# A change to a kernel

A Trainium2 kernel in raw Bass. Each change is traced through the code before it is run; then its result is given, and at the end why.

## The inputs

From the reference program:

~~~python
kernel_name = 'mk_gnn_preln_d4_gnn_r8_8dee88'
~~~

The reference program's inputs, by name, type and shape:

~~~text
x: float32 [12500, 128]
src: int32 [200000]
dst: int32 [200000]
edge_attr_128: float32 [200000, 128]
edge_weight: float32 [200000]
L0_gnn_u: float32 [1, 16]
L0_gnn_W1: float32 [272, 1024]
L0_gnn_b1: float32 [1024]
L0_gnn_W2: float32 [1024, 128]
L0_gnn_b2: float32 [128]
L1_gnn_w: float32 [128, 128]
L1_gnn_w_r: float32 [128, 128]
L1_gnn_att_w: float32 [384]
L1_gnn_loop_w: float32 [128, 128]
L2_gnn_W_src: float32 [128, 128]
L2_gnn_b_src: float32 [128]
L2_gnn_W_dst: float32 [128, 128]
L2_gnn_b_dst: float32 [128]
L3_gnn_batch_ptr: int32 [9]
L3_gnn_W_rel: float32 [128, 128]
L3_gnn_b_rel: float32 [128]
L3_gnn_W_root: float32 [128, 128]
L3_gnn_gamma: float32 [128]
L3_gnn_beta: float32 [128]
~~~

## The kernel

This version passes the check below. Parts that the changes do not touch are left out, as marked.

~~~python
import concourse.bass as bass
from concourse import mybir
from contextlib import ExitStack
F32 = mybir.dt.float32
I32 = mybir.dt.int32
U32 = mybir.dt.uint32
BF16 = mybir.dt.bfloat16
ALU = mybir.AluOpType
ACT = mybir.ActivationFunctionType
AX = mybir.AxisListType.X
D = 128
BE = 512
TP = 80
UN = 6
TW = 132
CT = 13
CE = CT * 128
# ... lines 18 to 20 left out
def gnn(nc, x, src, dst, ea, ew, u, W1, b1, W2, b2, w, w_r, att, loop_w, Ws, bs, Wd, bd_,
        Wrel, brel, Wroot, gamma, beta, out):
    NN, NE = x.shape[0], src.shape[0]
    NBF = (NE - 4 * TP) // BE
    NR = NBF + 1
    NW = (NN + 127) // 128
    NG = (NN + 511) // 512
# ... lines 28 to 33 left out
    NCK = (NE + CE - 1) // CE
    NL = NE - (NCK - 1) * CE
    NBT = (NL + 3 * NW + BE - 1) // BE
    NBP = 4 * (NCK - 1) + NBT
# ... lines 38 to 44 stand in the diff
    t1d = dram("t1d", (NP, TW))
# ... lines 46 to 56 stand in the diff
        return top.enter_context(nc.sbuf_tensor(name, shape, dt))
    NC = max(NN + 132, 12632)
# ... lines 59 to 65 stand in the diff
    GS = sb("GS", [128, UN, 4, TW])
    XR = sb("XR", [128, max(UN * BE, 4 * NPC, 5 * NBQ, 2 * NR * 4)])
# ... lines 68 to 70 left out
    ID = sb("ID", [128, 128])
# ... lines 72 to 75 left out
    IOB = sb("IOB", [128, 128], BF16)
    IP = sb("IP", [128, 1])
# ... lines 78 to 82 left out
    GF = GS[:].rearrange("p s r f -> p (s r f)")
    PS = top.enter_context(nc.psum_tensor("PS", [128, 8, 512], F32))
# ... lines 85 to 94 left out
        def sem(self, name):
            if name not in self.s:
                nsem[0] += 1
                self.s[name] = nc.alloc_semaphore(name=f"{name}_{nsem[0]}")
            return self.s[name]
        def on(self, eng):
            def add(f):
                self.q[eng].append(f)
                return f
            return add
        def tile(self, shape, dt=F32, name="w"):
            self.nt += 1
            nsem[0] += 1
            return self.ctx.enter_context(nc.sbuf_tensor(f"{name}{nsem[0]}", shape, dt))
# ... lines 109 to 120 left out
    def chain(e, sem):
        n = [0]
        def link(ins):
            n[0] += 1
            ins.then_inc(sem, 1)
            e.wait_ge(sem, n[0])
        return link
    def ranges(e, part, col, n, top_=None):
        return nc.values_load_multi_w_load_instructions(
            RNG[32 * part:32 * part + 1, bass.ds(col, n)], engines=[e.engine], min_val=0, max_val=top_ or NN + 1,
# ... lines 131 to 138 stand in the diff
            e.iota(IO[:], [[1, 128]], base=0, channel_multiplier=0, allow_small_or_imprecise_dtypes=True)
            e.iota(IP[:], [[0, 1]], base=0, channel_multiplier=1, allow_small_or_imprecise_dtypes=True)
            e.memset(ONE[:], 1.0)
            link(e.memset(ID[:], 0.0))
            link(e.affine_select(out=ID[:], in_=ID[:], compare_op=ALU.not_equal, fill=1.0, base=0,
# ... lines 144 to 160 stand in the diff
            e.tensor_copy(IDB[:], ID[:])
            e.tensor_copy(ONB[:], ONE[:])
            e.tensor_copy(IOB[:], IO[:]).then_inc(c, 1)
            e.wait_ge(c, 1)
        p.run()
    def turn_rows(p, ready, pairs):
        tr, cp = p.sem("tr"), p.sem("cp")
# ... lines 168 to 178 left out
        def _(e):
            for k, (f, t, ci, r) in enumerate(jobs):
                c0, n = chunks[ci]
                e.wait_ge(tr, k + 1)
                o = t.rearrange("p (b r) -> p b r", r=4)[:, c0:c0 + n, r]
                e.tensor_copy(o, PS[:, k % 8, 0:n]).then_inc(cp, 1)
            e.wait_ge(cp, len(jobs))
# ... lines 186 to 191 left out
        ld, st, dv, rs = (p.sem(n) for n in ("ld", "st", "dv", "rs"))
# ... lines 193 to 226 left out
        def _(e):
            e.wait_ge(dv, 3)
            for ci, (c0, n) in enumerate(chunks):
                e.dma_start(rngd[c0:c0 + n, :], rg[0:n, ci, :]).then_inc(st, 16)
            e.wait_ge(st, 16 * NCH)
            e.dma_start(RNG[0:1, 0:2 * NR], rngd.rearrange("(o r) t -> o (r t)", o=1)).then_inc(rs, 16)
            e.wait_ge(rs, 16)
        turn_rows(p, (dv, 3), [(fl[2], keys)] + [(fl[i], t) for i, t in full])
    B0 = AREA[:, NC:2 * NC]
    _o = [0]
    def take(n, dt=F32):
# ... lines 238 to 245 stand in the diff
    LISTEND = _o[0]
# ... lines 247 to 252 left out
    YT = AREA[:, 2 * NC + 5300:3 * NC]
# ... lines 254 to 261 left out
        def _(e):
            e.tensor_copy(IDX, SF).then_inc(p.sem("ix"), 1)
            e.wait_ge(p.sem("ix"), 1)
# ... lines 265 to 275 left out
        ld, lw, pz, dv, mm, tp, cp, st, wp = (p.sem(k) for k in ("ld", "lw", "pz", "dv", "mm", "tp", "cp", "st", "wp"))
# ... lines 277 to 373 left out
    def p_rank():
# ... lines 375 to 392 left out
        LOWF = p.tile([128, 128])
        oh, tt, rk, ga, gs, sm, sl, dv, g, lb, st = (p.sem(k) for k in (
            "oh", "tt", "rk", "ga", "gs", "sm", "sl", "dv", "g", "lb", "st"))
        sets = [list(range(c, min(n, c + k5))) for c in range(0, n, k5)]
        @p.on("gpsimd")
        def _(e):
            e.memset(MSK, 1.0).then_inc(g, 1)
            e.memset(LOWF[:], 1.0).then_inc(g, 1)
            e.wait_ge(g, 2)
            e.memset(MSK.rearrange("p (c a) -> p c a", a=98)[:, :, 0], 0.0)
            e.affine_select(out=LOWF[:], in_=LOWF[:], compare_op=ALU.is_gt, fill=0.0, base=0,
                            pattern=[[1, 128]], channel_multiplier=-1).then_inc(g, 1)
        @p.on("sync")
        def _(e):
            e.wait_ge(gs, 5 * len(sets))
            e.dma_start(nid.rearrange("(o k) -> o k", o=1), NGA[0:1, :]).then_inc(st, 16)
            e.wait_ge(dc, 1)
            e.dma_start(dgd.rearrange("(w n) -> w n", n=128), DT_[0:98, :]).then_inc(st, 16)
            e.wait_ge(st, 32)
# ... lines 412 to 515 left out
        def _(e):
# ... lines 517 to 554 left out
# ... lines 555 to 560 stand in the diff
        LOWF, IOX = p.tile([128, 128]), p.tile([128, NBQ])
# ... lines 562 to 569 stand in the diff
            e.dma_start(NGR[0:n], nid.rearrange("(c a) -> c a", a=98)).then_inc(ld, 16)
        @p.on("gpsimd")
        def _(e):
            e.memset(LOWF[:], 1.0).then_inc(g, 1)
            e.wait_ge(g, 1)
            e.affine_select(out=LOWF[:], in_=LOWF[:], compare_op=ALU.is_gt, fill=0.0, base=0,
                            pattern=[[1, 128]], channel_multiplier=-1).then_inc(g, 1)
            e.iota(IOX[:], [[1, NBQ]], base=0, channel_multiplier=0, allow_small_or_imprecise_dtypes=True).then_inc(g, 1)
        @p.on("vector")
        def _(e):
# ... lines 580 to 585 left out
# ... lines 586 to 598 stand in the diff
            e.nop().then_inc(mm, 1)
            e.wait_ge(mm, 4)
# ... lines 601 to 605 left out
            link(e.tensor_tensor(DR[0][0:99], DT[0:99], d3[0:99, 0, :], ALU.subtract))
# ... lines 607 to 613 stand in the diff
                m = min(512, NBQ - q)
# ... lines 615 to 635 left out
        def _(e):
            e.wait_ge(ld, 16)
            e.wait_ge(g, 3)
            e.matmul(PS[:, 4, 0:98], ONE[0:n, :], NGR[0:n], start=True, stop=True).then_inc(mm, 1)
            e.matmul(PS[0:n, 5, 0:98], LOWF[0:n, 0:n], NGR[0:n], start=True, stop=True).then_inc(mm, 1)
# ... lines 641 to 646 stand in the diff
                m = min(512, NBQ - q)
                i = e.matmul(PS[:, 6 + q // 512, 0:m], ONB[0:98, :], WG[0:98, q:q + m], start=True, stop=True)
            i.then_inc(mm, 1)
# ... lines 650 to 652 left out
    def p_perm():
        p = Phase()
        n = NCK
        y0 = NPC + 4
# ... lines 657 to 667 left out
        h6, py, ph, og, mp, mg, ev, io, eg, kb = (p.sem(k) for k in ("h6", "py", "ph", "og", "mp", "mg", "ev", "io", "eg", "kb"))
        @p.on("gpsimd")
        def _(e):
            e.iota(KI6, [[1, 16], [0, 6]], base=0, channel_multiplier=0, allow_small_or_imprecise_dtypes=True).then_inc(kb, 1)
            e.iota(IOG, [[1, 512]], base=0, channel_multiplier=0, allow_small_or_imprecise_dtypes=True).then_inc(io, 1)
# ... lines 673 to 731 left out
    def p_post():
        p = Phase()
# ... lines 734 to 741 stand in the diff
        RT = [X0[:, 3 * k4 + 1024 * i:3 * k4 + 1024 * i + 1024].bitcast(BF16).rearrange("c (j r k) -> c j r k", j=4, r=4)
# ... lines 743 to 763 stand in the diff
                            dgd[0:512 * (NG - 1)].rearrange("(g p j) -> p g j", p=128, j=4)).then_inc(do, 16)
            e.dma_start(DOUT[0:m, 4 * (NG - 1):4 * NG],
                        dgd[512 * (NG - 1):512 * (NG - 1) + 4 * m].rearrange("(p j) -> p j", j=4)).then_inc(do, 16)
            e.wait_ge(dv, 4)
# ... lines 768 to 774 stand in the diff
                e.dma_start(rowspd[i].rearrange("(c k) -> c k", c=n), RT[i][0:n].rearrange("c j r k -> c (j r k)")).then_inc(st, 16)
            e.wait_ge(st, 96)
            e.wait_ge(do, 32 if NG > 1 else 16)
        @p.on("vector")
        def _(e):
# ... lines 780 to 786 left out
            link(e.tensor_scalar(LOI, KJ, 7, None, ALU.arith_shift_right))
# ... lines 788 to 809 stand in the diff
# ... lines 810 to 832 left out
    def batches(e, nb, step, un=UN):
# ... lines 834 to 839 left out
    def unit_ranges(e, nb, part, un=UN):
# ... lines 841 to 849 left out
    def edge_pass(p, nb, tail, width, part, keys, feats, ready, rstep, ACC, count=False, srel=False):
        acc, mmd, oh, bd, dv, kx = (p.sem(n) for n in ("acc", "mmd", "oh", "bd", "dv", "kx"))
# ... lines 852 to 860 left out
        def sel(e, s, kl):
            return e.tensor_tensor(SEL[s % 3], IO[:, 0:width].unsqueeze(1).to_broadcast([128, 4, width]),
                                   kl.unsqueeze(2).to_broadcast([128, 4, width]), ALU.is_equal)
# ... lines 864 to 999 left out
    def load_ea(p, bd, off=2):
        ready = [p.sem(f"ea{s}") for s in range(UN)]
# ... lines 1002 to 1019 left out
    def gather(p, bd, table, idx, wide):
        ready = [p.sem(f"g{s}") for s in range(UN)]
        @p.on("gpsimd")
        def _(e):
            for b in range(NR):
# ... lines 1025 to 1028 left out
                for r in range(4):
                    c = 4 * b + r
                    e.indirect_dma_start(GS[0:m, s, r, 0:wide], None, table,
                                         bass.IndirectOffsetOnAxis(ap=idx[0:m, c:c + 1].bitcast(U32), axis=0)
                                         ).then_inc(ready[s], 16)
            for s in range(UN):
                e.wait_ge(ready[s], 64 * (NIT + (s == 0)))
# ... lines 1036 to 1051 stand in the diff
                e.wait_ge(ready[s], 16 * ((nb - 1 - s) // GRING + 1))
        return ready
    def p_l0():
# ... lines 1055 to 1070 stand in the diff
        n = grows[g]
        return ap[512 * g:512 * g + 4 * n, :].rearrange("(p j) f -> p (j f)", j=4)
    def jp(ap, g):
        return ap[:, 512 * g:512 * g + 4 * grows[g]].rearrange("f (p j) -> f j p", j=4)
# ... lines 1075 to 1114 left out
    def l0_nodes(p):
# ... lines 1116 to 1127 left out
        WW = p.tile([128, 128])
# ... lines 1129 to 1134 stand in the diff
        t0, c0, ph, hd, py, pb = (p.sem(k) for k in ("t0", "c0", "ph", "hd", "py", "pb"))
        t1, c1, t2, c2, pre, prd = (p.sem(k) for k in ("t1", "c1", "t2", "c2", "pre", "prd"))
        @p.on("sync")
        def _(e):
# ... lines 1139 to 1163 left out
            e.dma_start(DIN[0:n, 4 * (NG - 1):4 * NG],
                        degd[512 * (NG - 1):512 * (NG - 1) + 4 * n].rearrange("(p j) -> p j", j=4)).then_inc(dd, 16)
            e.wait_ge(dd, 48 if NG > 1 else 32)
            for i in range(4):
# ... lines 1168 to 1179 stand in the diff
            e.wait_ge(ed, 1)
# ... lines 1181 to 1216 left out
            def turn1(g):
# ... lines 1218 to 1225 left out
                if g:
                    e.wait_ge(c2, g)
# ... lines 1228 to 1238 stand in the diff
        @p.on("scalar")
# ... lines 1240 to 1276 left out
        def _(e):
# ... lines 1278 to 1293 left out
            def tail(g):
                n = grows[g]
                e.wait_ge(t1, g + 1)
# ... lines 1297 to 1306 stand in the diff
            e.tensor_copy(V12[:], PS[:, 6, 8:10])
# ... lines 1308 to 1312 left out
            for g in range(NG):
                if g + 1 < NG:
# ... lines 1315 to 1331 stand in the diff
        c = p.sem("c")
        @p.on("gpsimd")
        def _(e):
            e.memset(R[32:33, :], M0).then_inc(p.sem("mi"), 1)
            e.memset(R[64:65, :], 0.0).then_inc(p.sem("mi"), 1)
            e.wait_ge(p.sem("mi"), 2)
        @p.on("vector")
        def _(e):
            link = chain(e, c)
            v = RNG[0:1, 0:2 * NR].rearrange("o (b t) -> o b t", t=2)
# ... lines 1342 to 1348 stand in the diff
            link(e.tensor_tensor(T[:], T[:], Q[1][:], ALU.subtract))
# ... lines 1350 to 1352 left out
        T, Q = p.tile([8, NK]), [p.tile([8, NK], BF16) for _ in range(3)]
# ... lines 1354 to 1366 stand in the diff
        bd = p.sem("bd")
# ... lines 1368 to 1376 left out
        au, ac, acs, aw, kx = (p.sem(k) for k in ("au", "ac", "acs", "aw", "kx"))
# ... lines 1378 to 1484 left out
        def need(e, sem, b, back=0, more=0):
# ... lines 1486 to 1715 left out
        def _(e):
            for t, d in zip(raw, specs):
                e.dma_start(t[:], d).then_inc(wl, 16)
            for t, d in zip(rw, rows):
                e.dma_start(t[:], d.rearrange("(o f) -> o f", o=1)).then_inc(wl, 16)
# ... lines 1721 to 1732 left out
        def _(e):
            for k, t in enumerate(done + rep):
                e.wait_ge(wt, k + 1)
                e.tensor_copy(t[:], PS[:, 7, 0:128]).then_inc(wc, 1)
        return raw, done, rw, rep, wc, n
    def nodes(p, xin, hin, xout, turned, mm, evac, combine, finish, souts, ready, norm="act", side=None):
        xl, gl = [p.sem(f"xl{i}") for i in range(3)], [p.sem(f"gl{i}") for i in range(3)]
        tp_, tc, pmm, ev, cb, fi = (p.sem(k) for k in ("tp", "tc", "pmm", "ev", "cb", "fi"))
        nr = Norm(p, "q")
        st = [[p.sem(f"st{a}_{i}") for i in range(3)] for a in range(len(souts) + 1)]
# ... lines 1743 to 1868 left out
        raw, wt_, _, _, wc, nw = weights(p, [w, w_r])
# ... lines 1870 to 1878 left out
        ll, wp, wq, dv, rin, rdn = (p.sem(k) for k in ("ll", "wp", "wq", "dv", "rin", "rdn"))
# ... lines 1880 to 1895 left out
        def _(e):
            e.wait_ge(ll, 16)
            e.wait_ge(wc, nw)
            e.matmul(PS[:, 7, 0:128], raw[0][:], LW[:], start=True, stop=True).then_inc(wp, 1)
        @p.on("scalar")
        def _(e):
            e.wait_ge(rin, 1)
            e.activation(TMP[:], TMP[:], ACT.Sqrt).then_inc(rdn, 1)
# ... lines 1904 to 1961 left out
        nodes(p, x1d, t1d, x2d, True, mm, evac, combine, finish, [(t3d, T3O, t3s), (t2d, TO, None)], (wq, 1), side=(side, t3s))
        p.run()
    KQ = XR[:, 0:4 * NBQ]
    GP = XR[:, 4 * NBQ:5 * NBQ].bitcast(I32)
# ... lines 1966 to 1995 stand in the diff
                e.transpose(PS[0:NITQ, k % 8, 0:128], kv[:, k // 4, k % 4, :], ID[:]).then_inc(tp, 1)
        @p.on("scalar")
        def _(e):
            for k in range(4 * UN):
                e.wait_ge(tp, k + 1)
                e.activation(RT[:, k // 4, k % 4, :], PS[0:NITQ, k % 8, 0:128], ACT.Copy).then_inc(cp, 1)
            e.wait_ge(cp, 4 * UN)
# ... lines 2003 to 2012 left out
    def past(e, sem, b, back, each=1):
        n = b + 1 - back
        if not isinstance(n, int) or n > 0:
            e.wait_ge(sem, n * each)
# ... lines 2017 to 2026 left out
        OUT = [GF[:, 512 * s:512 * s + 512] for s in range(UN)]
# ... lines 2028 to 2031 left out
        ra, rb, kb, oh, gm, ev, rz = (p.sem(k) for k in ("ra", "rb", "kb", "oh", "gm", "ev", "rz"))
        st = [p.sem(f"st{s}") for s in range(UN)]
# ... lines 2034 to 2043 left out
            def step(b, s, it):
                e.wait_ge(ev, b + 1)
                e.dma_start(xv[bass.ds(b, 1)].rearrange("b p k -> (b p) k"), OUT[s]).then_inc(st[s], 16)
# ... lines 2047 to 2088 left out
            def step(b, s, it):
                e.wait_ge(kb, b + 1)
                past(e, gm, b, 3)
                e.tensor_scalar(OHT[s % 3], PS[:, s % 3, :], IP[:, 0:1], None, ALU.is_equal).then_inc(oh, 1)
# ... lines 2093 to 2133 left out
    UP = 8
    def produce_p(table):
        p = Phase()
        A0 = [0]
        def area(n):
            A0[0] += n
            return AREA[:, A0[0] - n:A0[0]]
# ... lines 2141 to 2147 stand in the diff
        K2F, PC, SP_ = area(128), area(1), area(NCK)
        FL, TY, TZ = p.tile([1, 1], I32), p.tile([1, 1]), p.tile([128, 1])
        zero = TZ[:, 0:1].to_broadcast([128, 128])
        tl, rl = [p.sem(f"tl{i}") for i in range(2)], [p.sem(f"rl{i}") for i in range(2)]
# ... lines 2152 to 2158 stand in the diff
            e.wait_ge(fl, 2)
# ... lines 2160 to 2174 left out
        def split(e, i, sem_, n0, out_):
# ... lines 2176 to 2181 left out
            e.tensor_tensor(TS[i], TS[i], out_[:, 1, :], ALU.subtract).then_inc(sem_, 1)
# ... lines 2183 to 2192 stand in the diff
                    e.wait_ge(st[s], 16 * ((NBP - 1 - s) // UP + 1))
# ... lines 2194 to 2229 left out
        def _(e):
            f = flag(e)
            with e.If(f <= 128):
# ... lines 2233 to 2239 left out
                load(1, 1)
# ... lines 2241 to 2247 stand in the diff
                        e.wait_ge(kb, b + 3)
# ... lines 2249 to 2253 left out
        def _(e):
# ... lines 2255 to 2268 left out
            with e.If(f <= 128):
                def step(b, s, it):
# ... lines 2271 to 2282 stand in the diff
                def unit(b, wv, n):
                    e.wait_ge(kb, n)
                    e.wait_ge(pq, n + b)
                    e.tensor_scalar(OHT[0], PS[:, 0, :], PC[:, 0:1], None, ALU.is_equal).then_inc(oh, 1)
# ... lines 2287 to 2293 stand in the diff
        def _(e):
# ... lines 2295 to 2336 left out
    def sum_pass(p, nb, inq, keys, ready, ACC, weight=None):
        acc, oh, dv, bd, kx, mm = (p.sem(k) for k in ("acc", "oh", "dv", "bd", "kx", "mm"))
        wd = p.sem("wd") if weight is not None else None
# ... lines 2340 to 2346 stand in the diff
# ... lines 2347 to 2350 left out
        def fast_vector(e):
# ... lines 2352 to 2366 left out
            def add(b, q, w_):
                e.wait_ge(bd, b + 3)
                past(e, acc, b, 1)
# ... lines 2370 to 2376 stand in the diff
                    add(b - 2, (s + 1) % 3, e.snap((w1, w2)[s], min_val=0, max_val=NN + 1))
# ... lines 2378 to 2448 left out
        def _(e):
            if inq:
                fast_tensor(e)
            else:
# ... lines 2453 to 2455 left out
                with e.Else():
                    def unit(s, wv, n):
                        e.wait_ge(oh, n)
                        for r in range(4):
                            i = e.matmul(PS[:, 0, 0:128], feats(s)[:, r, :], SEL[0][:, r, :], start=(r == 0), stop=(r == 3))
# ... lines 2461 to 2466 stand in the diff
                e.wait_ge(p.sem("wl"), 16)
                def step(b, s, it, last):
                    e.wait_ge(ready[s], it * 16 + 16)
                    for r in range(4):
                        i = e.activation(feats(s)[:, r, :], feats(s)[:, r, :], ACT.Copy,
                                         scale=weight[:, bass.ds(b * 4 + r, 1)])
                    i.then_inc(wd, 1)
# ... lines 2474 to 2485 stand in the diff
# ... lines 2486 to 2492 left out
        raw, mats, _, rep, wc, nw = weights(p, [Ws, Wd], [bs, bd_])
        Q, P2S, TY = p.tile([128, 4, D]), p.tile([128, 4, D]), p.tile([1, 1])
        dv, cc = p.sem("dv"), p.sem("cc")
# ... lines 2496 to 2530 left out
    def p_l3_nodes():
# ... lines 2532 to 2534 left out
        dv, ff = p.sem("dv"), p.sem("ff")
        @p.on("vector")
        def _(e):
            link = chain(e, dv)
            e.wait_ge(wc, nw)
            link(e.tensor_scalar(RC[:], DIN, 1.0, None, ALU.max))
            e.tensor_tensor(mats[1][:], mats[1][:], ID[:], ALU.add)
            link(e.reciprocal(RC[:], RC[:]))
# ... lines 2543 to 2559 left out
        def finish(e, g, n, nr):
# ... lines 2561 to 2571 left out
            return e.scalar_tensor_tensor(out=TO[s][0:n], in0=Y, scalar=0.0, in1=XT3[g % 3][0:n],
# ... lines 2573 to 2579 stand in the diff
# ... lines 2580 to 2593 left out
    shape = inputs["x"].shape
# ... lines 2595 to 2598 left out
~~~

## The check

Each version is built for the chip and then run in the instruction-level simulator with its race detector on. The run must end, and the outputs must be finite and agree with the reference within bounds. A version can fail by a data race, a semaphore race, a deadlock, NaN or inf, wrong values, a read of memory that it has not written, or a refusal by the build. The simulator fills memory that was never written with NaN and refuses most reads of bytes that still belong to an earlier tile. The race detector takes semaphore waits and drains, with what follows from them, as order. Queue order serves between TensorE's matmuls and transposes, except in the row-tile case below; on another engine it does not order a compute instruction's write after an earlier compute instruction's read, whatever the distance. It also counts as data races, when nothing orders them, two engines on one PSUM bank and 32-partition quadrant, reads included; two matmuls from different row tiles of one tiling mode into one bank and quadrant; and two Pool instructions in which different Q7 cores both read or both write the same 16 partitions, the cores being counted from each operand's start partition. A wait on an engine's compute instruction covers its earlier compute instructions. Most reads of SBUF or PSUM bytes last written under another tensor's name are refused, padding included.

## Change 1, to the kernel above

~~~diff
--- before.py
+++ after.py
@@ -38,7 +38,7 @@
     NPC = 4 * NCK
     NITQ = (((NE + 3 * NCK * NW) // 4 + 127 * NW + 127) // 128 + UN - 1) // UN
     NBQ = NITQ * UN
-    assert CE + 3 * 98 <= 4 * BE and NCK <= 128 and NITQ <= 128 and NBP >= 24 and NITQ >= 3
+    assert CE + 3 * 98 <= 4 * BE and NCK <= 127 and NITQ <= 128 and NBP >= 24 and NITQ >= 3
     def dram(name, shape, dt=F32):
         return nc.dram_tensor(name, shape, dt, kind="Internal").ap()
     x1d, x2d, x3d = (dram(n, (NP, D)) for n in ("x1d", "x2d", "x3d"))
@@ -46,11 +46,13 @@
     t2d, t3d, t4d = (dram(n, (NX, D)) for n in ("t2d", "t3d", "t4d"))
     rngd = dram("rngd", (NR, 2), I32)
     rngp = dram("rngp", (NCK, 8), I32)
-    keyd = dram("keyd", (128 * (NBQ + NPC), 5))
     xbuf = dram("xbuf", (128 * NBQ, 4 * D))
-    pbuf = dram("pbuf", (128 * NBP, 4 * D))
+    PW = 4 * D + 4
+    pbuf = dram("pbuf", (128 * NBP + 1, PW))
     rowsqd = dram("rowsqd", (NBQ, BE), BF16)
     rowspd = dram("rowspd", (2, NPC * BE), BF16)
+    sdf = dram("sdf", (max(NN + 132, 12632),))
+    gpd, cmd = dram("gpd", (128, NBQ), I32), dram("cmd", (128, 4 * NPC))
     kpd, ewpd, gqd = dram("kpd", (128, 4 * NPC)), dram("ewpd", (128, 4 * NPC)), dram("gqd", (128, NPC), I32)
     top = ExitStack()
     def sb(name, shape, dt=F32):
@@ -59,7 +61,7 @@
     AREA = sb("AREA", [128, 3 * NC])
     AB = AREA[:, 0:2 * NC].rearrange("p (a n) -> p a n", a=2)
     R = AREA[:, 2 * NC:3 * NC]
-    KI = sb("KI", [128, max(NR * 12, 1024)])
+    KI = sb("KI", [128, max(NR * 12, 1024, 9 * NPC)])
     KLD = KI[:, 0:NR * 4]
     IDX = KI[:, NR * 4:NR * 8].bitcast(I32)
     SREL = KI[:, NR * 8:NR * 12]
@@ -131,8 +133,8 @@
             skip_runtime_bounds_check_because="keys are node numbers")[1]
     def p_const():
         p = Phase()
-        z, c, zr = p.sem("z"), p.sem("c"), p.sem("zr")
-        ZT = p.tile([128, 128])
+        z, c, zr, pe = p.sem("z"), p.sem("c"), p.sem("zr"), p.sem("pe")
+        ZT, PE_ = p.tile([128, 128]), p.tile([1, PW])
         @p.on("gpsimd")
         def _(e):
             link = chain(e, z)
@@ -144,17 +146,25 @@
                                  pattern=[[-1, 128]], channel_multiplier=1))
         @p.on("sync")
         def _(e):
-            e.wait_ge(zr, 1)
+            e.wait_ge(zr, 3)
             k = 0
+            e.dma_start(pbuf[128 * NBP:128 * NBP + 1, :], PE_[:]).then_inc(pe, 16)
+            e.wait_ge(pe, 16)
+            for o in range(NN, NC, 128):
+                m = min(128, NC - o)
+                e.dma_start(sdf[o:o + m].rearrange("(o f) -> o f", o=1), ZT[0:1, 0:m]).then_inc(zr, 16)
+                k += 1
             for t in (t2d, t3d, t4d):
                 for o in range(NN, NX, 128):
                     m = min(128, NX - o)
                     e.dma_start(t[o:o + m, :], ZT[0:m, :]).then_inc(zr, 16)
                     k += 1
-            e.wait_ge(zr, 1 + 16 * k)
+            e.wait_ge(zr, 3 + 16 * k)
         @p.on("vector")
         def _(e):
             e.memset(ZT[:], 0.0).then_inc(zr, 1)
+            e.memset(PE_[:, 0:4 * D], 0.0).then_inc(zr, 1)
+            e.memset(PE_[:, 4 * D:PW], 255.0).then_inc(zr, 1)
             e.memset(DEG[:], 0.0)
             e.memset(RNG[:], 0)
             e.wait_ge(z, 2)
@@ -238,8 +248,7 @@
         v = B0[:, _o[0]:_o[0] + n]
         _o[0] += n
         return v if dt == F32 else v.bitcast(dt)
-    MP = take(5 * NPC)
-    SI = take(NPC, I32)
+    CMS = take(4 * NPC)
     V3 = take(128)
     HTS = take(1056)
     H1S = take(512)
@@ -555,6 +564,47 @@
             e.matmul(PS[0:98, 0, 0:128], SX, GD, start=True, stop=False)
             e.matmul(PS[0:98, 0, 0:128], SX2, ID[:], start=False, stop=True).then_inc(dq, 1)
         p.run()
+    z0 = LISTEND + 5 * NCK * CT
+    QST, DVT, OWF = B0[:, z0:z0 + 128], B0[:, z0 + 128:z0 + 256], B0[:, z0 + 256:z0 + 256 + NBQ]
+    assert z0 + 256 + NBQ <= NC
+    NB3 = (3 * NBQ + 1) // 2
+    QBD = R[:, 0:NBQ].bitcast(BF16).rearrange("p (b d) -> p b d", d=2)
+    DB = R[:, NBQ:NBQ + NB3].bitcast(BF16)[:, 0:3 * NBQ].rearrange("p (b t) -> p t b", t=3)
+    GPZ = NBQ + NB3
+    GPM = NCK + 2
+    def p_gp():
+        p = Phase()
+        m = GPM
+        IOX, QB = YT[:, 0:NBQ], YT[:, NBQ:2 * NBQ]
+        RS = [YT[:, 2 * NBQ + NBQ * i:3 * NBQ + NBQ * i] for i in range(2)]
+        g, mm, dv = (p.sem(k) for k in ("g", "mm", "dv"))
+        @p.on("gpsimd")
+        def _(e):
+            e.iota(IOX, [[1, NBQ]], base=0, channel_multiplier=0, allow_small_or_imprecise_dtypes=True).then_inc(g, 1)
+        @p.on("vector")
+        def _(e):
+            link = chain(e, dv)
+            e.wait_ge(g, 1)
+            e.wait_ge(mm, 1)
+            def table(k):
+                return PS[0:m, 2 * k:2 * k + 2, :].rearrange("p a n -> p (a n)")[:, 0:NBQ]
+            link(e.scalar_tensor_tensor(out=QB[0:m], in0=IOX[0:m], scalar=-128.0, in1=table(0), op0=ALU.mult, op1=ALU.add))
+            link(e.tensor_scalar(QB[0:m], QB[0:m], 0.0, 128.0, ALU.max, ALU.min))
+            e.tensor_copy(QBD[0:m], QB[0:m].unsqueeze(2).to_broadcast([m, NBQ, 2]))
+            link(e.tensor_copy(RS[0][0:m], table(1)))
+            link(e.tensor_copy(DB[0:m, 0, :], RS[0][0:m]))
+            link(e.tensor_tensor(RS[1][0:m], RS[0][0:m], DB[0:m, 0, :], ALU.subtract))
+            link(e.tensor_copy(DB[0:m, 1, :], RS[1][0:m]))
+            link(e.tensor_tensor(RS[0][0:m], RS[1][0:m], DB[0:m, 1, :], ALU.subtract))
+            link(e.tensor_copy(DB[0:m, 2, :], RS[0][0:m]))
+        @p.on("tensor")
+        def _(e):
+            for k, t in ((0, QST), (1, DVT)):
+                for a, q in enumerate(range(0, NBQ, 512)):
+                    n = min(512, NBQ - q)
+                    i = e.matmul(PS[0:m, 2 * k + a, 0:n], t[0:98, 0:m], OWF[0:98, q:q + n], start=True, stop=True)
+            i.then_inc(mm, 1)
+        p.run()
     def p_bases():
         p = Phase()
         n = NCK
@@ -562,8 +612,10 @@
         PK = p.tile([128, max(UN * NQ3, NBQ // 3)])
         NGR, LBI, TB, TBI, PRE, DQ, ONS = (p.tile([128, 98]) for _ in range(7))
         LBG, DD = p.tile([128, 99]), p.tile([128, 99])
+        VTS = p.tile([128, 128])
         CTI, DT, WG = p.tile([128, 98], I32), p.tile([128, NCK]), p.tile([128, NBQ], BF16)
         DR, TBT = [p.tile([128, NCK]) for _ in range(2)], p.tile([128, 1])
+        QSX, VX, QE, TB8, TST = p.tile([128, 98]), p.tile([128, 98]), p.tile([128, 98]), p.tile([128, 98]), p.tile([128, 1])
         ld, g, dv, mm = (p.sem(k) for k in ("ld", "g", "dv", "mm"))
         @p.on("sync")
         def _(e):
@@ -586,13 +638,19 @@
             link(e.tensor_tensor(LBG[0:n, 0:98], LBI[0:n], NGR[0:n], ALU.subtract))
             e.wait_ge(mm, 2)
             link(e.tensor_scalar(CTI[:], PS[:, 4, 0:98], 127.0, None, ALU.add))
+            e.tensor_copy(QE[:], PS[:, 4, 0:98])
+            e.memset(VX[:], float(2 ** 17))
             e.tensor_copy(PRE[0:n], PS[0:n, 5, 0:98])
             link(e.tensor_scalar(CTI[:], CTI[:], 7, None, ALU.arith_shift_right))
             link(e.tensor_copy(TB[:], CTI[:]))
             link(e.tensor_tensor_scan(TBI[:], ONS[:], TB[:], 0.0, ALU.mult, ALU.add))
             link(e.tensor_tensor(TB[:], TBI[:], TB[:], ALU.subtract))
             link(e.scalar_tensor_tensor(out=DQ[0:n], in0=TB[0:n], scalar=128.0, in1=PRE[0:n], op0=ALU.mult, op1=ALU.add))
+            link(e.scalar_tensor_tensor(out=QSX[:], in0=TB[:], scalar=128.0, in1=QE[:], op0=ALU.mult, op1=ALU.add))
+            link(e.tensor_copy(QSX[0:n], DQ[0:n]))
             link(e.tensor_tensor(DQ[0:n], DQ[0:n], LBG[0:n, 0:98], ALU.subtract))
+            link(e.tensor_scalar(TST[:], IP[:], 512.0, None, ALU.mult))
+            link(e.tensor_scalar(VX[0:n], DQ[0:n], -1.0, TST[0:n, 0:1], ALU.mult, ALU.add))
             e.tensor_copy(DD[0:n, 0:1], DQ[0:n, 0:1])
             e.tensor_copy(DD[0:n, 98:99], DQ[0:n, 97:98])
             link(e.tensor_tensor(DD[0:n, 1:98], DQ[0:n, 1:98], DQ[0:n, 0:97], ALU.subtract))
@@ -607,7 +665,16 @@
             link(e.tensor_copy(d3[0:99, 1, :], DR[0][0:99]))
             link(e.tensor_tensor(DR[1][0:99], DR[0][0:99], d3[0:99, 1, :], ALU.subtract))
             e.tensor_copy(d3[0:99, 2, :], DR[1][0:99])
+            e.tensor_copy(TST[0:98], PS[0:98, 2, 0:1])
+            e.tensor_copy(QST[0:98, 0:n + 1], PS[0:98, 7, 0:n + 1])
+            e.tensor_copy(QST[0:98, n + 1:n + 2], PS[0:98, 7, 0:1])
+            e.tensor_copy(DVT[0:98, n + 1:n + 2], PS[0:98, 3, 0:1])
+            e.memset(DVT[0:98, 0:1], 0.0)
+            link(e.tensor_copy(VTS[0:98], PS[0:98, 3, 0:128]))
+            e.tensor_tensor(DVT[0:98, 1:n + 1], VTS[0:98, 1:n + 1], VTS[0:98, 0:n], ALU.subtract)
+            link(e.tensor_scalar(OWF[0:98], IOX[0:98], TST[0:98, 0:1], None, ALU.is_ge))
             link(e.tensor_scalar(WG[0:98], IOX[0:98], TBT[0:98, 0:1], None, ALU.is_ge))
+            link(e.tensor_tensor(OWF[0:97], OWF[0:97], WG[0:97], ALU.subtract))
             e.nop().then_inc(mm, 1)
             e.wait_ge(mm, 6)
             for q in range(0, NBQ, 512):
@@ -641,6 +708,9 @@
             e.wait_ge(mm, 3)
             e.transpose(PS[0:99, 4, 0:n], LBG[0:n], ID[0:n, 0:n])
             e.transpose(PS[0:99, 5, 0:n], DD[0:n], ID[0:n, 0:n])
+            e.transpose(PS[0:98, 2, 0:128], TB[:], ID[:])
+            e.transpose(PS[0:98, 7, 0:128], QSX[:], ID[:])
+            e.transpose(PS[0:98, 3, 0:128], VX[:], ID[:])
             e.transpose(PS[0:98, 6, 0:128], TBI[:], ID[:]).then_inc(mm, 1)
             e.wait_ge(mm, 5)
             for q in range(0, NBQ, 512):
@@ -734,8 +804,7 @@
         n, k4 = NCK, 4 * NPC
         y0 = NPC + 4
         S2 = YT[:, y0:y0 + 2 * k4].rearrange("p (k t) -> p k t", t=2)
-        PF = AREA[:, 2 * NC:2 * NC + 5 * NBQ]
-        assert 5 * NBQ <= 5000 and y0 + 2 * k4 <= NC - 5300
+        assert y0 + 2 * k4 <= NC - 5300
         CM, KJ, LOI = (X0[:, k4 * i:k4 * i + k4].bitcast(I32) for i in range(3))
         KF, LOF, HIF = (AREA[:, NC + LISTEND + k4 * i:NC + LISTEND + k4 * i + k4] for i in range(3))
         assert 3 * k4 + LISTEND <= NC
@@ -743,21 +812,14 @@
               for i in range(2)]
         EWS = X0[:, 3 * k4 + 2048:4 * k4 + 2048]
         assert 4 * k4 + 2048 <= NC
-        GL, PRI, VM, GF_, T1, T2 = (XR[:, NPC * i:NPC * i + NPC] for i in range(6))
-        GI, TI, TJ = (GF[:, NPC * i:NPC * i + NPC].bitcast(I32) for i in range(3))
-        g, dv, st, tp, cp, pf, ac, do = (p.sem(k) for k in ("g", "dv", "st", "tp", "cp", "pf", "ac", "do"))
-        mv = MP.rearrange("p (b t) -> p b t", t=5)
+        GL, VM, GF_ = (XR[:, NPC * i:NPC * i + NPC] for i in range(3))
+        GI = GF[:, 0:NPC].bitcast(I32)
+        g, dv, st, tp, cp, ac, do = (p.sem(k) for k in ("g", "dv", "st", "tp", "cp", "ac", "do"))
         @p.on("gpsimd")
         def _(e):
-            v = PF.rearrange("p (b t) -> p b t", t=5)
-            e.memset(v[:, :, 0:4], 255.0).then_inc(pf, 1)
-            e.memset(v[:, :, 4], 0.0).then_inc(pf, 1)
-            e.iota(GL, [[0, NCK], [128, 4]], base=0, channel_multiplier=1, allow_small_or_imprecise_dtypes=True)
-            e.iota(PRI, [[128, NPC]], base=0, channel_multiplier=1, allow_small_or_imprecise_dtypes=True).then_inc(g, 1)
+            e.iota(GL, [[0, NCK], [128, 4]], base=0, channel_multiplier=1, allow_small_or_imprecise_dtypes=True).then_inc(g, 1)
         @p.on("sync")
         def _(e):
-            e.wait_ge(pf, 2)
-            e.dma_start(keyd[0:128 * NBQ, :].rearrange("(p b) t -> p (b t)", p=128), PF).then_inc(st, 16)
             m = grows[NG - 1]
             if NG > 1:
                 e.dma_start(DOUT[:, 0:4 * (NG - 1)].rearrange("p (g j) -> p g j", j=4),
@@ -768,7 +830,8 @@
             e.dma_start(kpd, KF).then_inc(st, 16)
             e.wait_ge(ac, 1)
             e.dma_start(ewpd, EWS).then_inc(st, 16)
-            e.wait_ge(dv, 13)
+            e.wait_ge(dv, 12)
+            e.dma_start(cmd, CMS).then_inc(st, 16)
             e.dma_start(gqd, GI).then_inc(st, 16)
             e.wait_ge(cp, 32)
             for i in range(2):
@@ -788,22 +851,11 @@
             link(e.tensor_copy(HIF, LOI))
             link(e.tensor_scalar(CM, CM, 255, None, ALU.bitwise_and))
             e.wait_ge(g, 1)
-            e.tensor_copy(mv[:, :, 0:4], CM.rearrange("p (b t) -> p b t", t=4))
-            e.tensor_copy(mv[:, :, 4], PRI)
+            e.tensor_copy(CMS, CM)
             e.tensor_scalar(VM, S2[:, :, 0].rearrange("p (b r) -> p b r", r=4)[:, :, 0], 0.0, None, ALU.is_gt)
             link(e.scalar_tensor_tensor(out=GF_, in0=GQR, scalar=0.5, in1=GL, op0=ALU.mult, op1=ALU.add))
             link(e.tensor_tensor(GF_, GF_, VM, ALU.mult))
-            link(e.tensor_scalar(PRI, PRI, float(128 * NBQ), None, ALU.add))
             link(e.tensor_copy(GI, GF_))
-            link(e.tensor_scalar(TI, GI, 127, None, ALU.bitwise_and))
-            link(e.tensor_scalar(TJ, GI, 7, None, ALU.arith_shift_right))
-            e.tensor_copy(T1, TI)
-            link(e.tensor_copy(T2, TJ))
-            link(e.scalar_tensor_tensor(out=T1, in0=T1, scalar=float(NBQ), in1=T2, op0=ALU.mult, op1=ALU.add))
-            link(e.tensor_tensor(T1, T1, PRI, ALU.subtract))
-            link(e.tensor_tensor(T1, T1, VM, ALU.mult))
-            link(e.tensor_tensor(T1, T1, PRI, ALU.add))
-            link(e.tensor_copy(SI, T1))
         @p.on("tensor")
         def _(e):
             e.wait_ge(dv, 8)
@@ -1036,16 +1088,21 @@
         return ready
     GRING = 12
     def gslot(s):
-        return GF[:, 512 * s:512 * s + 512] if s < 6 else R[:, 512 * (s - 6):512 * (s - 5)]
-    def gather_groups(p, bd, buf, idx, nb):
+        return GF[:, PW * s:PW * s + PW] if s < 6 else R[:, PW * (s - 6):PW * (s - 5)]
+    def gather_groups(p, bd, buf, idx, nb, kept=None):
         ready = [p.sem(f"g{s}") for s in range(GRING)]
+        m = buf.shape[1]
         @p.on("gpsimd")
         def _(e):
+            if kept:
+                e.wait_ge(p.sem("il"), 16)
             for b in range(nb):
                 s = b % GRING
                 if b >= GRING:
                     e.wait_ge(bd, b - GRING + 3)
-                e.indirect_dma_start(gslot(s), None, buf,
+                    if kept:
+                        e.wait_ge(kept, b - GRING + 1)
+                e.indirect_dma_start(gslot(s)[:, 0:m], None, buf,
                                      bass.IndirectOffsetOnAxis(ap=idx[:, b:b + 1].bitcast(U32), axis=0)
                                      ).then_inc(ready[s], 16)
             for s in range(min(GRING, nb)):
@@ -1055,16 +1112,6 @@
         p = Phase()
         ready = load_ea(p, p.sem("bd"), 3)
         edge_pass(p, NR, TP, 48, 0, KLD, lambda s: EA[:, s], ready, 16, AB[:, 0, :], count=True, srel=True)
-        sc = [p.sem(f"sc{i}") for i in range(12)]
-        @p.on("gpsimd")
-        def _(e):
-            for b in range(NBP):
-                if b >= 12:
-                    e.wait_ge(sc[b % 12], 16 * (b // 12))
-                e.indirect_dma_start(keyd, bass.IndirectOffsetOnAxis(ap=SI[:, b:b + 1].bitcast(U32), axis=0),
-                                     MP[:, 5 * b:5 * b + 5], None).then_inc(sc[b % 12], 16)
-            for i in range(12):
-                e.wait_ge(sc[i], 16 * ((NBP - 1 - i) // 12 + 1))
         l0_nodes(p)
         p.run()
     def rowsl(ap, g):
@@ -1129,6 +1176,24 @@
         W1U = XR[0:16, 2048:3072]
         ed, wl, dd = p.sem("edone"), p.sem("wl"), p.sem("dd")
         degd = dram("degd", (min(NP, NC),))
+        BG = (NBQ + NG - 1) // NG
+        BE_ = 170 // BG
+        o_ = GPZ
+        TH = [R[:, o_ + 64 * BG * i:o_ + 64 * BG * i + 64 * BG].bitcast(BF16).rearrange("p (b k) -> p b k", k=128) for i in range(2)]
+        o_ += 128 * BG
+        GSM, QLN = R[:, o_:o_ + NBQ], R[:, o_ + NBQ:o_ + 2 * NBQ]
+        GPI = R[:, o_ + 2 * NBQ:o_ + 3 * NBQ].bitcast(I32)
+        o_ += 3 * NBQ
+        SDR = [R[0:1, o_ + 512 * i:o_ + 512 * i + 512] for i in range(2)]
+        assert o_ + 1024 <= NC
+        th, mg, eg, ql, gz, gs = (p.sem(k) for k in ("th", "mg", "eg", "ql", "gz", "gs"))
+        sr = [p.sem(f"sr{i}") for i in range(2)]
+        def lot(g):
+            return range(min(NBQ, BG * g), min(NBQ, BG * g + BG))
+        @p.on("gpsimd")
+        def _(e):
+            e.wait_ge(dd, 16)
+            e.iota(QLN, [[128, NBQ]], base=0, channel_multiplier=1, allow_small_or_imprecise_dtypes=True).then_inc(ql, 1)
         xl = [p.sem(f"xl{i}") for i in range(4)]
         xs, hs = [p.sem(f"xs{i}") for i in range(4)], [p.sem(f"hs{i}") for i in range(2)]
         n0, n1 = Norm(p, "n"), Norm(p, "m")
@@ -1168,12 +1233,17 @@
                 e.wait_ge(xs[i], 16 * ((NG + 3 - i) // 4))
             for i in range(2):
                 e.wait_ge(hs[i], 16 * ((NG + 1 - i) // 2))
+                e.wait_ge(sr[i], 16 * ((NG + 1 - i) // 2))
+            e.wait_ge(gs, 4)
+            e.dma_start(gpd, GPI).then_inc(dd, 16)
+            e.wait_ge(dd, 64 if NG > 1 else 48)
         def store(e, g):
             n = grows[g]
             e.wait_ge(pb, g + 1)
             e.dma_start(rowsl(x1d, g), XT[g % 4][0:n].rearrange("p j f -> p (j f)")).then_inc(xs[g % 4], 16)
             e.wait_ge(c2, g + 1)
             e.dma_start(rowsl(t1d, g), HT[g % 2][0:n].rearrange("p j f -> p (j f)")).then_inc(hs[g % 2], 16)
+            e.dma_start(sdf[512 * g:512 * g + 4 * n].rearrange("(o f) -> o f", o=1), SDR[g % 2][:, 0:4 * n]).then_inc(sr[g % 2], 16)
         @p.on("tensor")
         def _(e):
             e.wait_ge(wl, 16 * 8)
@@ -1228,11 +1298,21 @@
                 for j in range(4):
                     e.matmul(PS[0:n, 6, j:j + 1], H1T[0][:, n * j:n * j + n], V12[:, 0:1], start=True, stop=True)
                 e.matmul(PS[0:1, 7, 0:4 * n], V12[:, 1:2], H1T[0][:, 0:4 * n], start=True, stop=True).then_inc(t2, 1)
+            def places(g):
+                e.wait_ge(th, g + 1)
+                if g >= BE_:
+                    e.wait_ge(eg, g // BE_)
+                for k, b in enumerate(lot(g)):
+                    o = 3 * (b - BG * (g - g % BE_))
+                    i = e.matmul(PS[:, 4, o:o + 3], TH[g % 2][0:GPM, k, :], DB[0:GPM, :, b], start=True, stop=True,
+                                 skip_group_check=True)
+                (i if lot(g) else e.nop()).then_inc(mg, 1)
             turn0(0)
             for g in range(NG):
                 if g + 1 < NG:
                     turn0(g + 1)
                 mlp(g)
+                places(g)
                 if g:
                     turn1(g - 1)
             turn1(NG - 1)
@@ -1297,10 +1377,40 @@
                 e.tensor_copy(H1T[0][:, 0:4 * n], PS[:, 5, 0:4 * n]).then_inc(c1, 1)
                 e.wait_ge(t2, g + 1)
                 e.tensor_copy(HT[g % 2][0:n, :, D], PS[0:n, 6, 0:4])
-                if g == 0:
-                    e.wait_ge(dd, 16)
-                e.tensor_copy(jp(R[0:1, :], g), PS[0:1, 7, 0:4 * n].rearrange("o (j p) -> o j p", j=4)).then_inc(c2, 1)
+                if g >= 2:
+                    e.wait_ge(sr[g % 2], 16 * (g // 2))
+                e.tensor_copy(SDR[g % 2][:, 0:4 * n].rearrange("o (p j) -> o j p", j=4),
+                              PS[0:1, 7, 0:4 * n].rearrange("o (j p) -> o j p", j=4)).then_inc(c2, 1)
+            def compare(g):
+                if g >= NG:
+                    return
+                if g >= 2:
+                    e.wait_ge(mg, g - 1)
+                v = lot(g)
+                k = len(v)
+                if k:
+                    e.tensor_tensor(TH[g % 2][0:GPM, 0:k, :].rearrange("p b (a d) -> p b a d", d=2),
+                                    IOB[0:GPM].rearrange("p (a d) -> p a d", d=2).unsqueeze(1).to_broadcast([GPM, k, 64, 2]),
+                                    QBD[0:GPM, v[0]:v[0] + k, :].unsqueeze(2).to_broadcast([GPM, k, 64, 2]), ALU.is_ge
+                                    ).then_inc(th, 1)
+                else:
+                    e.nop().then_inc(th, 1)
+            def steps(g):
+                if g < 0 or ((g + 1) % BE_ and g != NG - 1):
+                    return
+                e.wait_ge(mg, g + 1)
+                a, z = BG * (g - g % BE_), lot(g).stop
+                if z > a:
+                    e.tensor_reduce(GSM[:, a:z], PS[:, 4, 0:3 * (z - a)].rearrange("p (b t) -> p b t", t=3), AX, ALU.add
+                                    ).then_inc(eg, 1)
+                else:
+                    e.nop().then_inc(eg, 1)
             e.wait_ge(ed, 1)
+            e.wait_ge(dd, 16)
+            e.memset(R[0:1, 0:GPZ], 0.0).then_inc(gz, 1)
+            e.wait_ge(gz, 1)
+            compare(0)
+            compare(1)
             e.memset(HT[0][:, :, D:TW], 0.0)
             e.memset(HT[1][:, :, D:TW], 0.0)
             e.wait_ge(pre, 1)
@@ -1315,17 +1425,27 @@
                     copy0(g + 1)
                 if g + 2 < NG:
                     first(g + 2)
+                steps(g - 1)
                 if g:
                     n1.scale(e, g - 1)
                     tail(g - 1)
                 post(g)
+                if g:
+                    compare(g + 1)
             n1.scale(e, NG - 1)
             tail(NG - 1)
+            steps(NG - 1)
+            link = chain(e, gs)
+            e.wait_ge(eg, (NG + BE_ - 1) // BE_)
+            e.wait_ge(ql, 1)
+            link(e.tensor_tensor(GSM, GSM, QLN, ALU.add))
+            link(e.tensor_scalar(GSM, GSM, float(128 * NBP), None, ALU.min))
+            link(e.tensor_copy(GPI, GSM))
+            e.nop().then_inc(gs, 1)
             e.wait_ge(c2, NG)
     FLAG = sb("FLAG", [1, 2], I32)
     FT = AB[0:1, 0, 0:NR]
     ONB3 = sb("ONB3", [3, 128], BF16)
-    sdf = dram("sdf", (NC,))
     sdd = dram("sdd", (3, NC), BF16)
     def p_flag():
         p = Phase()
@@ -1342,7 +1462,7 @@
             link(e.tensor_tensor(FT, v[:, :, 1], v[:, :, 0], ALU.subtract))
             e.tensor_copy(FLAG[:, 1:2], FT[:, 0:1])
             link(e.tensor_reduce(FLAG[:, 0:1], FT, AX, ALU.max))
-            e.wait_ge(ld, 32)
+            e.wait_ge(ld, 16)
             link(e.tensor_copy(Q[0][:], T[:]))
             link(e.tensor_tensor(T[:], T[:], Q[0][:], ALU.subtract))
             link(e.tensor_copy(Q[1][:], T[:]))
@@ -1354,13 +1474,11 @@
         ld, pr = p.sem("ld"), p.sem("pr")
         @p.on("sync")
         def _(e):
-            e.dma_start(sdf.rearrange("(o f) -> o f", o=1), R[0:1, :]).then_inc(ld, 16)
-            e.wait_ge(ld, 16)
             e.dma_start(T[:], sdf.rearrange("(p f) -> p f", p=8)).then_inc(ld, 16)
             e.wait_ge(pr, 1)
             for i in range(3):
                 e.dma_start(sdd[i].rearrange("(p f) -> p f", p=8), Q[i][:]).then_inc(ld, 16)
-            e.wait_ge(ld, 80)
+            e.wait_ge(ld, 64)
         p.run()
     def p_l1():
         p = Phase()
@@ -1966,30 +2084,22 @@
     KP = KI[:, 0:4 * NPC]
     GQ = KI[:, 4 * NPC:5 * NPC].bitcast(I32)
     EW = XR[:, 0:4 * NPC]
+    CMF = KI[:, 5 * NPC:9 * NPC]
     def p_keys():
         p = Phase()
-        QA = AB[:, 0, 0:5 * NBQ]
-        RT = AB[0:NITQ, 0, 5 * NBQ:5 * NBQ + UN * BE // 2].bitcast(BF16).rearrange("i (s r k) -> i s r k", s=UN, r=4)
-        ld, dv, tp, cp, st = (p.sem(k) for k in ("ld", "dv", "tp", "cp", "st"))
-        qv = QA.rearrange("p (b t) -> p b t", t=5)
+        RT = R[0:NITQ, 0:UN * BE // 2].bitcast(BF16).rearrange("i (s r k) -> i s r k", s=UN, r=4)
+        ld, tp, cp, st = (p.sem(k) for k in ("ld", "tp", "cp", "st"))
         kv = KQ.rearrange("p (i s r) -> p s r i", s=UN, r=4)
         @p.on("sync")
         def _(e):
-            e.dma_start(QA, keyd[0:128 * NBQ, :].rearrange("(p b) t -> p (b t)", p=128)).then_inc(ld, 16)
             e.dma_start(KP, kpd).then_inc(ld, 16)
             e.dma_start(GQ, gqd).then_inc(ld, 16)
             e.wait_ge(cp, 4 * UN)
             e.dma_start(rowsqd.rearrange("(i s) k -> i (s k)", s=UN), RT.rearrange("i s r k -> i (s r k)")).then_inc(st, 16)
             e.wait_ge(st, 16)
-            e.wait_ge(ld, 48)
-        @p.on("vector")
-        def _(e):
-            e.wait_ge(ld, 48)
-            e.tensor_copy(KQ.rearrange("p (b r) -> p b r", r=4), qv[:, :, 0:4])
-            e.tensor_copy(GP, qv[:, :, 4]).then_inc(dv, 1)
+            e.wait_ge(ld, 32)
         @p.on("tensor")
         def _(e):
-            e.wait_ge(dv, 1)
             for k in range(4 * UN):
                 if k >= 8:
                     e.wait_ge(cp, k - 7)
@@ -2141,7 +2251,8 @@
         TS = [area(128) for _ in range(2)]
         TPC = [area(192).bitcast(BF16).rearrange("n (k f) -> n k f", k=3) for _ in range(2)]
         OHT = [area(256).bitcast(BF16) for _ in range(4)]
-        OUT = [area(512) for _ in range(UP)]
+        OUT = [area(PW) for _ in range(UP)]
+        OKEY = [v[:, 4 * D:PW] for v in OUT]
         RWZ = area(2048)
         RW = [RWZ[:, 1024 * i:1024 * i + 1024].bitcast(BF16).rearrange("o (j k) -> o j k", j=4) for i in range(2)]
         K2 = area(64).bitcast(BF16)
@@ -2152,7 +2263,8 @@
         tb, kb, oh, gm, ev, k2, fl, pq = (p.sem(k) for k in ("tb", "kb", "oh", "gm", "ev", "k2", "fl", "pq"))
         un, bg, gl, gr_, gs, pc = (p.sem(k) for k in ("un", "bg", "gl", "gr", "gs", "pc"))
         st = [p.sem(f"st{s}") for s in range(UP)]
-        pv = pbuf.rearrange("(b p) k -> b p k", p=128)
+        pv = pbuf[0:128 * NBP, :].rearrange("(b p) k -> b p k", p=128)
+        kc, cl = p.sem("kc"), p.sem("cl")
         rv = rowspd.rearrange("d (c k) -> d c k", c=NCK)
         bv = rowspd.rearrange("d (b k) -> d b k", k=BE)
         def flag(e):
@@ -2183,10 +2295,12 @@
             e.wait_ge(sem_, n0 + 4)
         @p.on("sync")
         def _(e):
+            e.dma_start(CMF, cmd).then_inc(cl, 16)
             f = flag(e)
             with e.If(f <= 128):
                 def step(b, s, it):
                     e.wait_ge(ev, b + 1)
+                    e.wait_ge(kc, b + 1)
                     e.dma_start(pv[bass.ds(b, 1)].rearrange("b p k -> (b p) k"), OUT[s]).then_inc(st[s], 16)
                 peeled(e, NBP, UP, step)
                 for s in range(UP):
@@ -2241,7 +2355,7 @@
                 def step(b, s, it):
                     e.wait_ge(gm, b + 1)
                     past(e, st[s], it, 1, 16)
-                    e.activation(OUT[s], PS[:, 4 + s % 4, :], ACT.Copy).then_inc(ev, 1)
+                    e.activation(OUT[s][:, 0:4 * D], PS[:, 4 + s % 4, :], ACT.Copy).then_inc(ev, 1)
                     ck = it * 2 + s // 4
                     if s % 4 == 1 and not (isinstance(ck, int) and ck + 2 >= NCK):
                         e.wait_ge(tb, ck + 1)
@@ -2271,12 +2385,17 @@
                     e.wait_ge(kb, b + 1)
                     past(e, gm, b, 4)
                     e.tensor_scalar(OHT[s % 4], PS[:, s % 4, :], IP[:, 0:1], None, ALU.is_equal).then_inc(oh, 1)
+                    past(e, st[s], it, 1, 16)
+                    e.tensor_copy(OKEY[s], CMF[:, bass.ds(b * 4, 4)]).then_inc(kc, 1)
+                e.wait_ge(cl, 16)
                 peeled(e, NBP, UP, step)
             with e.Else():
+                e.wait_ge(cl, 16)
                 e.nop().then_inc(un, 1)
                 def first(b):
                     e.wait_ge(gs, b * 16 + 16)
-                    e.memset(OUT[0], 0.0).then_inc(bg, 1)
+                    e.memset(OUT[0][:, 0:4 * D], 0.0)
+                    e.tensor_copy(OKEY[0], CMF[:, bass.ds(b * 4, 4)]).then_inc(bg, 1)
                     e.tensor_copy(PC, IP[:]).then_inc(pq, 1)
                     e.wait_ge(bg, b + 1)
                     e.memset(TY[:], 0.0)
@@ -2287,7 +2406,7 @@
                     e.wait_ge(oh, n)
                     e.tensor_scalar(PC, PC, 128.0, None, ALU.add).then_inc(pq, 1)
                     e.wait_ge(gm, n)
-                    e.tensor_tensor(OUT[0], OUT[0], PS[:, 4, :], ALU.add).then_inc(un, 1)
+                    e.tensor_tensor(OUT[0][:, 0:4 * D], OUT[0][:, 0:4 * D], PS[:, 4, :], ALU.add).then_inc(un, 1)
                     e.wait_ge(un, n + 1)
                 units(e, unit, first)
         @p.on("tensor")
@@ -2340,7 +2459,7 @@
         SEL = [p.tile([128, 4, 128]) for _ in range(3)]
         KX, TY, TZ = p.tile([128, 4]), p.tile([1, 1]), p.tile([1, 1])
         def feats(s):
-            return gslot(s).rearrange("p (r f) -> p r f", r=4)
+            return gslot(s)[:, 0:4 * D].rearrange("p (r f) -> p r f", r=4)
         def sel(e, q, kl):
             return e.tensor_tensor(SEL[q][:], IO[:].unsqueeze(1).to_broadcast([128, 4, 128]),
                                    kl.unsqueeze(2).to_broadcast([128, 4, 128]), ALU.is_equal)
@@ -2370,7 +2489,9 @@
                 e.tensor_tensor(ACC[:, bass.ds(w_, 128)], ACC[:, bass.ds(w_, 128)], PS[:, q, 0:128], ALU.add
                                 ).then_inc(acc, 1)
             def step(b, s, it):
-                sel(e, s % 3, keys[:, bass.ds(b * 4, 4)]).then_inc(oh, 1)
+                if inq:
+                    e.wait_ge(ready[s], it * 16 + 16)
+                sel(e, s % 3, gslot(s)[:, 4 * D:PW] if inq else keys[:, bass.ds(b * 4, 4)]).then_inc(oh, 1)
                 if s >= 2:
                     add(b - 2, (s - 2) % 3, low[s - 2])
                 elif not isinstance(b, int) or b >= 2:
@@ -2461,6 +2582,14 @@
                         i.then_inc(mm, 1)
                     windows(e, unit)
             e.wait_ge(p.sem("edone"), 1)
+        if inq:
+            @p.on("scalar")
+            def _(e):
+                def step(b, s, it):
+                    e.wait_ge(ready[s], it * 16 + 16)
+                    e.activation(keys[:, bass.ds(b * 4, 4)], gslot(s)[:, 4 * D:PW], ACT.Copy).then_inc(p.sem("ks"), 1)
+                turns(e, nb, GRING, step)
+                e.wait_ge(p.sem("ks"), nb)
         if weight is not None:
             @p.on("scalar")
             def _(e):
@@ -2474,12 +2603,17 @@
                 batches(e, nb, step, GRING)
                 e.wait_ge(wd, nb)
     def aggregate(buf, idx, nb, inq, keys, ACC, weight=None):
+        carry = inq
         p = Phase()
         if weight is not None:
             @p.on("sync")
             def _(e):
                 e.dma_start(weight, ewpd).then_inc(p.sem("wl"), 16)
-        ready = gather_groups(p, p.sem("bd"), buf, idx, nb)
+        if carry:
+            @p.on("sync")
+            def _(e):
+                e.dma_start(idx, gpd).then_inc(p.sem("il"), 16)
+        ready = gather_groups(p, p.sem("bd"), buf, idx, nb, p.sem("ks") if carry else None)
         sum_pass(p, nb, inq, keys, ready, ACC, weight)
         p.run()
     def p_l2f():
@@ -2573,7 +2707,7 @@
                                           op0=ALU.max, op1=ALU.add)
         SC = nodes(p, x3d, t4d, None, True, mm, evac, combine, finish, [(out, TO, None)], (dv, 2), norm="dve")
         p.run()
-    for phase in (p_const, p_lists, p_cells, p_rank, p_bases, p_perm, p_post, p_l0, p_flag, p_l1, p_l1_nodes, p_keys, p_l2f,
+    for phase in (p_const, p_lists, p_cells, p_rank, p_bases, p_perm, p_post, p_gp, p_l0, p_flag, p_l1, p_l1_nodes, p_l2f, p_keys,
                   p_l2b, p_l2_nodes, p_l3, p_l3_nodes):
         phase()
 _INS = ["x", "src", "dst", "edge_attr_128", "edge_weight", "L0_gnn_u", "L0_gnn_W1", "L0_gnn_b1", "L0_gnn_W2",
~~~

### Trace

1. Diff, in order.
- Assert to `NCK <= 127`; `keyd` goes, `pbuf` becomes 516 wide plus one row, and `sdf`, `gpd`, `cmd` are declared early. `KI` gets a floor of `9 * NPC`.
- `p_const`: `PE_`, `pe`, `zr` to 3, zeroing of the `sdf` tail. `CMS` replaces `MP` and `SI`.
- New `p_gp`: `QST`, `DVT`, `OWF` to `QBD`, `DB`; PSUM banks 0-3.
- `p_bases`: new tiles, transposes into banks 2, 3, 7.
- `p_post`: key filling and scatter index go, `cmd` store comes.
- Gathers use slots of `PW`; the scatter in `p_l0` goes.
- `l0_nodes`: `compare`, `places` (bank 4), `steps`, `SDR`; semaphores th, mg, eg, ql, gz, gs, sr.
- `p_flag`: `ld` waits fall. `p_keys` moves after `p_l2f`, and `RT` moves to `R`.
- `produce_p`: `CMF`, `OKEY`, kc, cl. `sum_pass`: keys come from slots, a scalar copy raises `ks`. `aggregate` loads `gpd` under `il`.

2. `p_const`. Three vector memsets raise `zr` to 3; sync waits for 3 before any DMA raises it, so no DMA can meet that wait. `PE_` is 512 zeros and four 255s, all written before the store. The final wait is `3 + 16 * k`, and the `sdf` loop adds to `k`. Closed.

3. `p_bases`, order. `mm`: matmuls give 2, the vector nop 3, transposes 4, the second nop 5, the last matmuls 6. New transposes into banks 2, 7, 3 stand before the one that raises 4. Do later matmuls into bank 7 meet the vector read of `PS[0:98, 7, ...]`? The reads stand before `link(e.tensor_copy(VTS...))`, whose wait covers earlier vector instructions, and the nop comes after that. TensorE waits for 5. Closed. `VX` is filled with 2^17 and rows 0:n are rewritten after several links, so all 128 rows are defined; `QSX` and `TB` are full too.

4. `p_bases`, columns. `QST` column `n + 1` needs n + 2 <= 128. The assert admits 127, so n = 127 would break. The floor 12632 = 12500 + 132 suggests NN near 12500; with about 200000 edges NCK = 121, NBQ = 558, NG = 25. At n = 121 the last column is 122. The assert is loose but harmless at that size.

5. Meaning of the tables. Column c of `QST` is the start of chunk c in a window; `DVT` is the step of 512c - DQ. Column 0 of `DVT` is zero and column n + 1 repeats chunk 0's start and value. Column n steps to 2^17, which `min` turns into row 128 * NBP, the sentinel. The sum plus `QLN` gives 128b + p + 512c - DQ, the pbuf row. Clamped starts 0..128 are exact in bf16. Three bf16 parts carry the fp32 value. `OWF` is one for exactly one window per block, row 97 staying open to the end. Values are right.

6. `p_gp`. Matmuls of 512 and 46 columns fill banks 0-1 and 2-3; `mm` is raised by the last, covering all. Each vector op has at most one PSUM input, and SBUF operands start at partition 0. `YT` use ends at 4 * 558 = 2232 words, below its 7332. Every unlinked write is followed by a link. `QBD` ends at 558 and `DB` at 1395, without overlap.

7. Row 0 of `R`. Do degrees kept in `R[0:1]` suffer? Before the change `p_post` already filled `R` row 0 from `PF`, so layer 0 could not rely on its old contents. The layer may overwrite row 0 of the tables, which is why chunk 0 lives in row n + 1. After `dd` reaches 16 the vector zeroes `R[0:1, 0:GPZ]`, waits on gz, then compares; `QLN` also waits for dd. Ordered. Whether the edge pass writes other rows is not printed.

8. `places` and `steps`. BG = 23, BE_ = 7: 3 * 161 = 483 columns, within one bank. Lot 24 is 552..557, so no lot is empty and no nop stands in for a matmul increment. compare(2) waits mg 1, after places(0) read `TH[0]`. places(7) waits eg 1; steps(6) gives it after mg 7. The first trip has compare(0) and compare(1) ahead. Is there a cycle? In trip g the vector reaches steps(g-1), needing mg g from TensorE's previous trip, then tail(g-1), which needs turn1 after places(g); that needs compare(g), done in trip g-1, and eg from the steps call just passed. No cycle. At g = 24 steps runs again: eg ends at 4 = (25+6)//7. Use of bank 4 elsewhere in this phase is not printed; the printed lines use 5, 6, 7.

9. `SDR`. Writing at g = 2 waits sr[0] 16, the store of g = 0. The store waits c2. Final waits are 16 * 13 and 16 * 12 for 25 stores. `gs`: three links and a nop make 4, then `gpd` is stored; dd ends at 64. The layout `(p j)` matches node order, and the tail to NC was zeroed. `p_flag` now totals 16 + 48 = 64. Closed.

10. `R` space: 1395 + 2944 + 1674 + 1024 = 7037, below 12632.

11. `p_post` counts. The old wait 13 was on `GI`; one link before it went, so 12 is `GI` again. `st` loses keyd and gains cmd: 96 stays. `g` is one.

12. `produce_p`. `OKEY[s]` is written after the store of the same slot eight batches earlier (st[s] at 16 * it); the store waits ev and kc. `cl` is waited for in both branches. `CMF` lies in `KI`, whose `KP` and `GQ` load comes later in `p_keys`. The slow branch writes features and keys before `bg`.

13. `sum_pass`. Slot reuse at b = 12 waits bd 3 and ks 1. The vector's key read precedes `oh`, on which the matmul depends, so bd covers it; the scalar read is covered by ks. Both readers wait on ready[s]. Slots take 3096 words in `GF` (3168) and in `R`. The gather from `xbuf` is cut to 512. Sentinel rows give key 255, so no column matches.

14. `p_keys` now reads `KQ` filled by the scalar engine in the phase before; `RT` in `R` avoids the accumulator in `AB`. `GP` is loaded under `il` before the first gather. `EW` overwrites `KQ` only later.

15. Forecast. No certain fault was found. The riskiest new access is bank 4, written by TensorE and reduced by the vector; `e.wait_ge(eg, g // BE_)` with `e.wait_ge(mg, g + 1)` orders those two. What remains is unseen: other users of bank 4, of rows of `R`, and the SBUF total with the new tiles. The version should pass.

Verdict before the run: it passes the check (chance of passing: 75 in 100).

### Result

The version passed the check. It also gave the right result on a Trainium2 chip.

## Why change 1 passed

A near version deadlocked:

~~~text
DeadlockException: Deadlock detected!
simulate(): machine quiescent with 54 timeline(s) still parked — deadlock:
  core 0 I-14716: parked on SemWait { wait: SyncWait { sync_type: semaphore, id: 158, ant_name: Some("c2_197"), wait_mode: sem_ge_imm, wait_value: Some(7), wait_reg: None }, receive_overhead_ns: 0 }
  core 0 I-15993: parked on SemWait { wait: SyncWait { sync_type: semaphore, id: 155, ant_name: Some("t1_194"), wait_mode: sem_ge_imm, wait_value: Some(7), wait_reg: None }, receive_overhead_ns: 7 }
[cut]
~~~

From that version to this one:

~~~diff
--- before.py
+++ after.py
@@ -1305,7 +1305,7 @@
                 for k, b in enumerate(lot(g)):
                     o = 3 * (b - BG * (g - g % BE_))
-                    e.matmul(PS[:, 4, o:o + 3], TH[g % 2][0:GPM, k, :], DB[0:GPM, :, b], start=True, stop=True,
-                             skip_group_check=True)
-                e.nop().then_inc(mg, 1)
+                    i = e.matmul(PS[:, 4, o:o + 3], TH[g % 2][0:GPM, k, :], DB[0:GPM, :, b], start=True, stop=True,
+                                 skip_group_check=True)
+                (i if lot(g) else e.nop()).then_inc(mg, 1)
             turn0(0)
             for g in range(NG):
@@ -1426,8 +1426,8 @@
                 if g + 2 < NG:
                     first(g + 2)
+                steps(g - 1)
                 if g:
                     n1.scale(e, g - 1)
                     tail(g - 1)
-                steps(g - 1)
                 post(g)
                 if g:
~~~

The easiest place to break is the point where the vector engine calls `steps(g - 1)`. At g = 7 TensorE's `places(7)` stops at `e.wait_ge(eg, g // BE_)`, which needs eg 1, before it issues `turn1(6)`. That increment comes from `steps(6)`, which itself needs mg 7, and `places(6)` already gave that one trip earlier. In this version `steps(g - 1)` stands before `tail(g - 1)`. The vector therefore reduces bank 4, raises eg and releases TensorE, and only then waits in `tail(6)` for t1 7.

In the near version `steps(g - 1)` stood after `tail(g - 1)`. `tail(6)` waits for t1 7 from `turn1(6)`, `turn1(6)` stands behind `places(7)`, `places(7)` waits for eg 1, and `steps(6)` stands behind `tail(6)`: a closed ring. The message shows I-15993 parked on t1_194 at 7, likely the vector in `tail(6)`. I-14716, parked on c2_197 at 7, is likely sync in `store(e, 6)`, a follower of the ring. The printed part of the message shows no wait on eg. The rule comes from the code: each queue runs its waits in order, so an increment must not stand behind a wait that depends on it. The group size 7 relies on NG 25 and NBQ 558, a reckoned size; the value 7 in the message agrees.

The trace in hindsight. The forecast was right. Step 8 decided it: it asked whether there is a cycle, found that `steps(g-1)` needs only mg g from TensorE's previous trip, and put it ahead of `tail(g-1)`, which needs `turn1` after `places(g)`. That is the ring of the near version, opened. Recounted: BG 23, BE_ 7, 483 columns, four eg increments, 13 and 12 stores, and 7037 words all hold for the assumed size. Step 4 rested on a guessed size; steps 7, 8 and 15 left users of `R`, users of bank 4 and the SBUF total to unprinted lines. The pass settles those doubts for the simulator, and the chip gave the right result.

To carry over. When a change adds a cross-engine wait inside a software-pipelined loop, follow the trip at which that wait first applies. Check that the increment it needs is issued before any wait on the other engine that depends on work queued behind it.
